# A change to a kernel

A Trainium2 kernel in raw Bass. Each change is traced through the code before it is run; then its result is given, and at the end why.

## The inputs

From the reference program:

~~~python
kernel_name = 'mk_gnn_resnorm_d2_gnn_r8_3b9643'
~~~

The reference program's inputs, by name, type and shape:

~~~text
x: float32 [6250, 48]
src: int32 [200000]
dst: int32 [200000]
edge_attr_40: float32 [200000, 40]
edge_weight: float32 [200000]
node_type_119: int32 [6250]
node_vec: float32 [6250]
L0_gnn_Wq: float32 [4, 48, 48]
L0_gnn_gq: float32 [4, 48]
L0_gnn_bq: float32 [4, 48]
L0_gnn_Wk: float32 [4, 48, 48]
L0_gnn_gk: float32 [4, 48]
L0_gnn_bk: float32 [4, 48]
L0_gnn_Wm: float32 [4, 48, 48]
L0_gnn_Wu: float32 [4, 96, 48]
L0_gnn_go: float32 [4, 48]
L0_gnn_bo: float32 [4, 48]
L0_gnn_F1W: float32 [40, 48]
L0_gnn_F1b: float32 [48]
L0_gnn_F2W: float32 [48, 48]
L0_gnn_F2b: float32 [48]
L0_gnn_gn: float32 [48]
L0_gnn_bn: float32 [48]
L0_gnn_emb: float32 [119, 32]
L0_gnn_adapt: float32 [32, 32]
~~~

## The kernel

This version passes the check below. Parts that the changes do not touch are left out, as marked.

~~~python
import concourse.bass as bass
import numpy as np
from concourse import mybir
from contextlib import ExitStack, contextmanager
F32 = mybir.dt.float32
BF16 = mybir.dt.bfloat16
F16 = mybir.dt.float16
I32 = mybir.dt.int32
ALU = mybir.AluOpType
ACT = mybir.ActivationFunctionType
AX = mybir.AxisListType.X
P = 128
N = 6250
E = 200000
H = 48
RBF = 40
LAYERS = 4
G = 32
# ... lines 19 to 22 left out
HI = -(-N // P)
NP = HI * P
# ... lines 25 to 28 left out
assert TURNS * ADJR == HI - 1
LASTN = N - (HI - 1) * P
GRP = 8
KE = -(-E // (P * GRP)) * GRP
# ... lines 33 to 35 left out
assert NG % RECR == 0
T = KE + HI - 1
TG = T // GRP
assert TG * GRP == T
# ... lines 40 to 42 left out
assert LEFT == 2
CHB = 4
CHUNKS = -(-T // P)
assert CHB * RK * GRP == P and (CHUNKS - 1) * CHB <= BODIES
TP = CHUNKS * P
PARS = 16 * 17
REC = RBF + H + 3
W0 = H + G + 1
W1 = H + 1
WK = 2 * H + 2
QW = 3 * H
UPG = 5
# ... lines 55 to 69 stand in the diff
class Steps:
    def __init__(self, eng, signal):
        self.eng, self.sem, self.base, self.k = eng, signal, 0, 0
    def __call__(self, ins):
# ... lines 74 to 83 left out
    def loop(self, n, per):
        base, k = self.base, self.k
        with self.eng.Fori(0, n) as i:
            self.base, self.k = base + k + i * per, 0
            yield i
            assert self.k == per, (self.k, per)
        self.base, self.k = base, k + n * per
def bc(ap, axis, n):
    a = ap.unsqueeze(axis)
    shape = list(a.shape)
    shape[axis] = n
    return a.to_broadcast(shape)
def build(nc, io, out):
    ctx = ExitStack()
    with ctx:
        def sem(name):
            return ctx.enter_context(nc.semaphore(name))
        def dram(name, shape, dt=F32):
            return nc.dram_tensor(name, shape, dt, kind="Internal").ap()
        def sbx(c):
            return lambda name, shape, dt=F32: c.enter_context(nc.sbuf_tensor(name, shape, dt))
        sb = sbx(ctx)
        recS = dram("recS", (P * T, REC))
        attD = dram("attD", (P, T, RBF))
        ohD = dram("ohD", (P, T * P), BF16)
        ohTD = dram("ohTD", (P, T * P), BF16)
        cellD = dram("cellD", (4, P * CW), I32)
        tileD = dram("tileD", (TP + P, 1), I32)
        uval = dram("uval", (UVN, 1))
# ... lines 113 to 120 stand in the diff
        iotai = sb("iotai", [P, P], I32)
        parti = sb("parti", [P, 1], I32)
        iota = sb("iota", [P, P])
        iota1 = sb("iota1", [P, P])
# ... lines 125 to 134 left out
        pick = sb("pick", [2 * GRP, GRP, P], BF16)
        epsc = sb("epsc", [P, 1])
        halfpi = sb("halfpi", [P, 1])
        nullK = sb("nullK", [1, WK])
# ... lines 139 to 144 stand in the diff
        f2w = sb("f2w", [H + 1, H])
        adapt = sb("adapt", [G, G])
        x0 = sb("x0", [P, HI, H])
        h = sb("h", [P, HI, H])
        mult = sb("mult", [P, HI])
        logm = sb("logm", [P, HI])
        dinv = sb("dinv", [P, HI])
        n1 = sb("n1", [P, HI])
        n2 = sb("n2", [P, HI])
        n3 = sb("n3", [P, HI])
        n4 = sb("n4", [P, HI])
        c1 = sb("c1", [P, 1])
        c2 = sb("c2", [P, 1])
        lasti = sb("lasti", [P, HI], I32)
        scratch = sb("scratch", [P, 4 * HI * H])
        cat = scratch[:, 0:2 * HI * H].rearrange("p (h c) -> p h c", c=2 * H)
        t0 = scratch[:, 0:HI * W0].rearrange("p (h c) -> p h c", c=W0)
        t1 = scratch[:, 2 * HI * H:3 * HI * H].rearrange("p (h c) -> p h c", c=H)
        t2 = scratch[:, 3 * HI * H:4 * HI * H].rearrange("p (h c) -> p h c", c=H)
        qs = scratch[:, 0:HI * QW // 2].bitcast(BF16).rearrange("p (h c) -> p h c", c=QW)
        es = scratch[:, 2 * HI * H:2 * HI * H + HI * QW // 2].bitcast(BF16).rearrange("p (h c) -> p h c", c=QW)
        stage = scratch[:, 0:P * QW // 2].bitcast(BF16)
        lists = sb("lists", [P, TP + T])
        idxT = lists[:, 0:TP].bitcast(I32)
        drop = lists[:, TP:TP + T]
        sums = lists[0:64 + H, 0:GA * P]
        keepT = sb("keepT", [P, T])
        qst = sb("qst", [P, 1], I32)
        stg = sb("stg", [P, RK, GRP], I32)
        st = sb("st", [P, 2, GRP, W1])
        ucar = sb("ucar", [P, 2])
        tslot = sb("tslot", [UPG, LAYERS * TG], I32)
        tnone = sb("tnone", [UPG, LAYERS * TG], I32)
        sort = ExitStack()
        sbs = sbx(sort)
        zero = sbs("zero", [P, T])
        rowi = [sbs(f"rowi{k}", [P, KE], I32) for k in range(2)]
        irow = sbs("irow", [P, T], I32)
        keyt = irow[:, 0:KE]
# ... lines 184 to 191 left out
        run = sbs("run", [HI, GRP + 1, HI])
# ... lines 193 to 210 left out
        cint = sbs("cint", [HI, HI], I32)
        cint1 = sbs("cint1", [HI, 1], I32)
        cs = sbs("cs", [HI, 4])
        tlb = sbs("tlb", [HI, P])
        cl4 = sbs("cl4", [HI, 4, HI], I32)
        clp = sbs("clp", [1, 4, UPAD], I32)
        cl = sbs("cl", [P, 4, CW], I32)
# ... lines 218 to 222 left out
        tci = sbs("tci", [P, CHUNKS + 1], I32)
# ... lines 224 to 227 left out
        ARENA = HI * (3 * H + WK)
        arena = sbl("arena", [P, ARENA])
        def part_of(lo, n):
            return arena[:, lo:lo + n]
        qkm = part_of(0, HI * 3 * H).rearrange("p (h c) -> p h c", c=3 * H)
        kt = part_of(HI * 3 * H, HI * WK).rearrange("p (h c) -> p h c", c=WK)
        Gk = part_of(0, RK * GRP * WK).rearrange("p (r s c) -> p r s c", r=RK, s=GRP)
        G0 = part_of(0, RK * GRP * W0).rearrange("p (r s c) -> p r s c", r=RK, s=GRP)
        at = RK * GRP * WK
        Qx = part_of(at, RK * GRP * QW // 2).bitcast(BF16).rearrange("p (r s c) -> p r s c", r=RK, s=GRP)
        at += RK * GRP * QW // 2
        prod = part_of(at, GRP * H).rearrange("p (s c) -> p s c", c=H)
        at += GRP * H
        xw = part_of(at, GRP * W1).rearrange("p (s c) -> p s c", c=W1)
        at += GRP * W1
        xr = part_of(at, GRP * W1).rearrange("p (s c) -> p s c", c=W1)
        at += GRP * W1
        xb = part_of(at, 3 * GRP * W1).bitcast(BF16).rearrange("p (q k s c) -> p q k s c", q=2, k=3, s=GRP)
        at += 3 * GRP * W1
        sA = part_of(at, HI * W1).rearrange("p (h c) -> p h c", c=W1)
        recL = part_of(at, RK * GRP * REC).rearrange("p (r s c) -> p r s c", r=RK, s=GRP)
# ... lines 249 to 254 stand in the diff
        assert 7 * UW <= ARENA and TP <= 2048 and 3 * 2048 <= ARENA
        att = sbl("att", [P, RK, GRP, RBF])
        oh4 = sbl("oh4", [P, RK, GRP, P], BF16)
        oh4T = sbl("oh4T", [P, RK, GRP, P], BF16)
        srcT = sbl("srcT", [P, TP])
        uvb = sbl("uvb", [P, UW])
        keepU = sbl("keepU", [P, UW])
        uS = sbl("uS", [P, UW], BF16)
        uD = sbl("uD", [P, UW], BF16)
        uix = sbl("uix", [P, UC], I32)
        udg = sbl("udg", [P, UC])
# ... lines 266 to 270 left out
        S = sbl("S", [P, 2, GRP])
# ... lines 272 to 283 left out
        adjr = sbw("adjr", [P, ADJR + 1, NP])
# ... lines 285 to 287 left out
        bank = [ctx.enter_context(nc.psum_tensor(f"bank{i}", [P, 512], F32)) for i in range(4)]
        class s:
# ... lines 290 to 313 left out
            ed_out = sem("ed_out")
            ed_ready = sem("ed_ready")
# ... lines 316 to 320 left out
            go = sem("go")
# ... lines 322 to 324 left out
            h_ready = sem("h_ready")
# ... lines 326 to 341 left out
            null = sem("null")
# ... lines 343 to 349 left out
            par = sem("par")
# ... lines 351 to 386 left out
            st_g = sem("st_g")
            st_out = [sem(f"st_out{q}") for q in range(2)]
            st_ready = sem("st_ready")
            std_ready = sem("std_ready")
# ... lines 391 to 397 stand in the diff
            u_T = sem("u_T")
            u_Tc = sem("u_Tc")
            u_done = sem("u_done")
# ... lines 401 to 404 left out
            ug = sem("ug")
            umarked = sem("umarked")
            ut_ready = sem("ut_ready")
            uv_ld = sem("uv_ld")
            var_ready = sem("var_ready")
# ... lines 410 to 414 left out
        recLi = recL.bitcast(I32)
        reci = rec[:, :, :, :].bitcast(I32)
# ... lines 417 to 419 left out
        edge_v = edgeD.rearrange("(c p) e -> p c e", p=P)
# ... lines 421 to 426 left out
        ea = io["edge_attr_40"]
        ea_v = ea[0:(P - 1) * KE].rearrange("(p t) c -> p t c", t=KE)
        ea_l = ea[E - KE:E].unsqueeze(0)
# ... lines 430 to 436 stand in the diff
            eng.dma_start(tile[0:P - 1, :], src[0:(P - 1) * KE].rearrange("(p t) -> p t", t=KE)).then_inc(signal, 16)
            eng.dma_start(tile[P - 1:P, :], src[E - KE:E].unsqueeze(0)).then_inc(signal, 16)
        def load_nodes(eng, tile, src, signal):
            spec = "(h p) c -> p h c" if len(src.shape) == 2 else "(h p) -> p h"
            eng.dma_start(tile[:, 0:HI - 1], src[0:(HI - 1) * P].rearrange(spec, p=P),
                          allow_slow_non_contiguous=len(src.shape) == 1).then_inc(signal, 16)
            eng.dma_start(tile[0:LASTN, HI - 1:HI], src[(HI - 1) * P:N].unsqueeze(1)).then_inc(signal, 16)
        @block.sync
        def _(sp):
# ... lines 446 to 448 left out
            for k, name in enumerate(("src", "dst")):
                load_edges(sp, rowi[k], io[name], s.keys)
            load_edges(sp, cw, io["edge_weight"], s.keys)
            load_nodes(sp, x0, io["x"], s.nodes)
            load_nodes(sp, mult, io["node_vec"], s.nodes)
            load_nodes(sp, zi, io["node_type_119"], s.nodes)
            sp.dma_start(f1w[:, :], io["L0_gnn_F1W"]).then_inc(s.par, 16)
            sp.dma_start(f1b[:, :], io["L0_gnn_F1b"].unsqueeze(1)).then_inc(s.par, 16)
            sp.dma_start(f2w[0:H, :], io["L0_gnn_F2W"]).then_inc(s.par, 16)
            sp.dma_start(f2w[H:H + 1, :], io["L0_gnn_F2b"].unsqueeze(0)).then_inc(s.par, 16)
            sp.dma_start(adapt[:, :], io["L0_gnn_adapt"]).then_inc(s.par, 16)
            for j, n in enumerate(("Wq", "Wk", "Wm")):
                sp.dma_start(wqkm[:, :, j * H:(j + 1) * H], io["L0_gnn_" + n].rearrange("l a b -> a l b")).then_inc(s.par, 16)
            sp.dma_start(wu[:, :, :], io["L0_gnn_Wu"].rearrange("l a b -> a l b")).then_inc(s.par, 16)
            for n, t in lnp.items():
                sp.dma_start(t[:, :, :], io["L0_gnn_" + n].unsqueeze(0).to_broadcast([P, LAYERS, H])).then_inc(s.par, 16)
            for n, t in lnn.items():
                sp.dma_start(t[:, :, :], io["L0_gnn_" + n].unsqueeze(0).unsqueeze(0).to_broadcast([P, 1, H])).then_inc(s.par, 16)
# ... lines 467 to 472 stand in the diff
                    sp.dma_start(rec[lo:hi, b, :, 0:RBF], ea_v[lo:hi, cols, :]).then_inc(s.rec_in[b], 16)
                sp.dma_start(rec[P - 1:P, b, :, 0:RBF], ea_l[:, cols, :]).then_inc(s.rec_in[b], 16)
            for b in range(RECR):
# ... lines 476 to 478 left out
            sp.dma_start(cellD[:, HI * HI:].unsqueeze(0), clp[:, :, :]).then_inc(s.cells_out, 16)
# ... lines 480 to 484 left out
            sp.dma_start(irow[:, :], tileD[0:T].rearrange("t a -> a t").to_broadcast([P, T])).then_inc(s.tile_ld, 16)
            def next_tiles(k):
                sp.dma_start(qst[:, :], tileD[bass.ds(P * k, P), :]).then_inc(s.qi_ld, 16)
            next_tiles(0)
            sp.wait_ge(s.t0_ready, 1)
            sp.dma_start(by_node(tab0), t0).then_inc(s.tab0_w, 16)
            sp.wait_ge(s.t0_ready, 2)
            sp.dma_start(tabQ.rearrange("h (p c) -> p h c", p=P), es).then_inc(s.tab0_w, 16)
# ... lines 493 to 498 left out
            def blocks_out(ps, k):
                sp.wait_ge(s.q_g, 16 * CHUNKS * ps + 16 * k + 16)
                sp.sem_inc(s.go, 1)
                sp.dma_start(Qexp[bass.ds(P * k, P), :], stage).then_inc(s.q_w, 16)
                next_tiles(k + 1)
            def load_q(ps, i, c, k):
                sp.wait_ge(s.q_w, 16 * CHUNKS * ps + 16 * k + 16)
                sp.sem_inc(s.go, 1)
                sp.dma_start(Qx[:, c, :, :], Qexp[bass.ds(GRP * (RK * i + c), GRP), :].rearrange("t (p c) -> p t c", p=P)).then_inc(s.qx_ld[c], 16)
            def load_l0(i, c):
                sp.dma_start(flat(recL[:, c, :, :]), rec_v[:, bass.ds(GRP * REC * (RK * i + c), GRP * REC)]).then_inc(s.rec_ld[c], 16)
# ... lines 510 to 530 left out
                        l0_beat(i, c, CHUNKS - 1)
            for k in range(2):
                sp.wait_ge(s.ed_cp, 2 * k + 2)
                lo, hi = (0, 8) if k == 0 else (8, CHUNKS)
# ... lines 535 to 540 stand in the diff
            with sp.Fori(0, LAYERS) as L:
                def load_ring(i, c):
                    tiles = GRP * (RK * i + c)
                    sp.dma_start(flat(att[:, c, :, :]), att_v[:, bass.ds(RBF * tiles, GRP * RBF)]).then_inc(s.ld[c], 16)
                    sp.dma_start(flat(oh4[:, c, :, :]), ohD[:, bass.ds(P * tiles, GRP * P)]).then_inc(s.ld[c], 16)
                    sp.dma_start(flat(oh4T[:, c, :, :]), ohTD[:, bass.ds(P * tiles, GRP * P)]).then_inc(s.ld[c], 16)
                def counts_out(i, c):
                    q = c % 2
                    for j in range(UPG):
                        slot = sp.value_load(tslot[j:j + 1, bass.ds(TG * L + RK * i + c, 1)], min_val=0, max_val=NP * HI + 2 * UPG)
                        if j == 0:
                            sp.wait_ge(s.cnt_done, TG * L + RK * i + c + 2)
                        sp.dma_start(adj[bass.ds(slot, P, HI), :], acc[:, UPG * q + j, :]).then_inc(s.cnt_out[q], 16)
                def beat(i, c, k):
                    if k is not None:
                        sp.wait_ge(s.pe_agg, TG * L + TG + RK * i + c)
                        sp.sem_inc(s.go, 1)
                        n = (c + RK - 1) // RK
                        load_ring(i + n, (c + RK - 1) % RK)
                        load_q(L + 1, i + n, (c + RK - 1) % RK, k)
# ... lines 561 to 575 stand in the diff
                with sp.Fori(0, CHUNKS - 1) as k:
                    for m in range(CHB):
                        for c in range(RK):
# ... lines 579 to 584 stand in the diff
                            beat(i, c, CHUNKS - 1 if RK * i + c + RK - 1 < TG else None)
            for q in range(2):
                sp.wait_ge(s.cnt_out[q], 1 + 16 * UPG * LAYERS * TG // 2)
            sp.wait_ge(s.px_ready, 1)
            with sp.Fori(0, STEPS) as L:
                def row(i, k):
                    sp.wait_ge(s.adj_used, HI * L + ADJR * i + k % ADJR + 1)
                    sp.dma_start(adjr[:, k, :], adj_v[bass.ds(ADJR * i + k % ADJR, 1), :, :].rearrange("i p c -> p (i c)")).then_inc(s.adj_in[k], 16)
                with sp.Fori(0, TURNS) as i:
                    for k in range(ADJR):
# ... lines 595 to 598 left out
            sp.dma_start(out[(HI - 1) * P:N].unsqueeze(1), h[0:LASTN, HI - 1:HI, :]).then_inc(s.stored, 16)
            sp.wait_ge(s.stored, 32)
        @block.gpsimd
        def _(pool):
# ... lines 603 to 605 left out
            for hi in range(HI):
                pool.indirect_dma_start(eb[:, hi, :], None, io["L0_gnn_emb"][:, :],
                                        bass.IndirectOffsetOnAxis(zi[:, hi:hi + 1], 0)).then_inc(s.emb_g, 16)
# ... lines 609 to 611 left out
            for w in range(CW):
                pool.indirect_dma_start(uval[:, :], bass.IndirectOffsetOnAxis(cl[:, 0, w:w + 1], 0),
                                        clf[:, 1, w:w + 1], None).then_inc(s.umarked, 16)
                pool.indirect_dma_start(udest[:, :], bass.IndirectOffsetOnAxis(cl[:, 2, w:w + 1], 0),
                                        cl[:, 3, w:w + 1], None).then_inc(s.umarked, 16)
            with pool.Fori(0, NG // RECR) as i:
                for b in range(RECR):
# ... lines 619 to 621 left out
                    for j in range(GRP):
                        pool.indirect_dma_start(recS[:, :], bass.IndirectOffsetOnAxis(pst[:, b, j:j + 1], 0),
                                                rec[:, b, j, :], None).then_inc(s.rec_out[b], 16)
            def blocks(ps, k):
                pool.wait_ge(s.qi_ld, 16 * CHUNKS * ps + 16 * k + 16)
                if not (isinstance(ps, int) and isinstance(k, int)):
                    pool.wait_ge(s.q_w, 16 * CHUNKS * ps + 16 * k)
                pool.sem_inc(s.go, 1)
                pool.indirect_dma_start(stage, None, tabQ[:, :], bass.IndirectOffsetOnAxis(qst[:, 0:1], 0)).then_inc(s.q_g, 16)
            def l0_beat(i, c):
                pool.wait_ge(s.rec_ld[c], 16 * i + 16)
                pool.sem_inc(s.go, 1)
                for j in range(GRP):
                    pool.indirect_dma_start(G0[:, c, j, :], None, tab0[:, :],
                                            bass.IndirectOffsetOnAxis(recLi[:, c, j, REC - 2:REC - 1], 0)).then_inc(s.gk_in[c], 16)
            def picks(ps):
                for q in range(2):
                    pool.wait_ge(s.st_out[q], 1 + 8 * TG * ps + 8 * TG)
                pool.sem_inc(s.go, 1)
# ... lines 641 to 648 stand in the diff
                            beat(CHB * k + m, c)
                        if m == 0:
                            blocks(ps, k + 1)
                for i in range(CHB * (CHUNKS - 1), BODIES + 1):
                    for c in range(RK):
# ... lines 654 to 662 stand in the diff
                    pool.sem_inc(s.go, 1)
# ... lines 664 to 679 stand in the diff
            act.sem_inc(s.rec_gate, 2)
            act.wait_ge(s.zero_set, 1)
            act.dma_start(uval.rearrange("(p t) a -> p (t a)", p=4), zero[0:4, 0:UVN // 4]).then_inc(s.zeroed, 16)
            act.dma_start(udest.rearrange("(p t) a -> p (t a)", p=4), zero[0:4, 0:UVN // 4].bitcast(I32)).then_inc(s.zeroed, 16)
            act.wait_ge(s.keys, 96)
            act.dma_start(recS.rearrange("(p r) c -> p (r c)", p=P).rearrange("p (a z) -> p a z", z=T),
                          bc(zero[:, :], 1, REC)).then_inc(s.zeroed, 16)
            act.wait_ge(s.dist_ready, 1)
            done(act, nc.scalar.activation(cw[:, :], cw[:, :], ACT.Sin, bias=halfpi[:, 0:1], scale=-float(np.pi) / 6.0), s.acts_ready, 1)
            act.wait_ge(s.mult_ready, 1)
            done(act, nc.scalar.activation(logm[:, :], logm[:, :], ACT.Ln), s.acts_ready, 2)
            act.wait_ge(s.deg_ready, 1)
            done(act, nc.scalar.activation(n4[:, :], n3[:, :], ACT.Sqrt), s.acts_ready, 3)
# ... lines 693 to 697 left out
            with act.Fori(0, NG // RECR) as i:
                for b in range(RECR):
# ... lines 700 to 706 left out
                    for m in range(2):
                        act.wait_ge(s.m_f1, 2 * g + m + 1)
                        nc.scalar.activation(hid[m][0:H, :], wide[1][0:H, 512 * m:512 * m + 512], ACT.Silu, bias=f1b[:, 0:1]).then_inc(s.m_hid, 1)
# ... lines 710 to 712 left out
            def state_out(ps, i, c):
                q, g = c % 2, RK * i + c
                act.wait_ge(s.st_ready, TG * ps + g + 1)
                act.dma_start(st_v[:, bass.ds(GRP * W1 * g, GRP * W1)], flat(st[:, q, :, :])).then_inc(s.st_out[q], 16)
            def turned_out(i, c):
# ... lines 718 to 720 left out
                act.dma_start(ohD[:, bass.ds(GRP * P * g, GRP * P)], flat(oh4[:, c, :, :])).then_inc(s.oh_out[c], 16)
                act.dma_start(att_v[:, bass.ds(GRP * RBF * g, GRP * RBF)].rearrange("p (s c) -> p s c", c=RBF), recL[:, c, :, 0:RBF]).then_inc(s.oh_out[c], 16)
                act.wait_ge(s.ot_cp, g + 1)
                act.dma_start(ohTD[:, bass.ds(GRP * P * g, GRP * P)], flat(oh4T[:, c, :, :])).then_inc(s.oh_out[c], 16)
# ... lines 725 to 748 left out
            def root(n):
                act.wait_ge(s.var_ready, n)
                done(act, nc.scalar.activation(n2[:, :], n1[:, :], ACT.Sqrt, bias=epsc[:, 0:1], scale=1.0 / H), s.std_ready, n)
            root(1)
            with act.Fori(0, LAYERS) as L:
# ... lines 754 to 760 left out
                def beat(i, c):
# ... lines 762 to 785 left out
            with act.Fori(0, STEPS) as L:
                act.wait_ge(s.g_ready, L + 1)
                def take(i, k):
                    act.wait_ge(s.adj_used, HI * L + ADJR * i + k % ADJR + 1)
                    nc.scalar.copy(blk[:, k, :], t1[:, bass.ds(ADJR * i + k % ADJR, 1), :].rearrange("p i c -> p (i c)")).then_inc(s.blk_ready, 1)
# ... lines 791 to 801 left out
        def _(pe):
# ... lines 803 to 824 left out
            pe.wait_ge(s.par, PARS)
# ... lines 826 to 897 left out
            def gather_up(ps, i, c):
                q = c % 2
                pe.wait_ge(s.lo_ready, TG * ps + RK * i + c + 1)
# ... lines 901 to 923 left out
            pe.wait_ge(s.ed_ready, 1)
# ... lines 925 to 932 left out
            with pe.Fori(0, LAYERS) as L:
                pe.wait_ge(s.ug, 16 * UC * L + 16 * UC)
# ... lines 935 to 939 left out
                pe.wait_ge(s.h_ready, L + 1)
# ... lines 941 to 963 left out
                def beat(i, c):
# ... lines 965 to 1048 left out
        def _(dve):
# ... lines 1050 to 1053 left out
            def tt(o, x, y, op):
                return V.tensor_tensor(o, x, y, op)
            def ts(o, x, a, b, op0, op1=None):
                return V.tensor_scalar(o, x, a, b, op0) if op1 is None else V.tensor_scalar(o, x, a, b, op0, op1)
            def stt(o, x, a, y, op0, op1):
                return V.scalar_tensor_tensor(o, x, a, y, op0, op1)
            def int_copy(o, i_):
                return V.tensor_scalar(o, i_, 0, None, ALU.add)
            done(dve, V.memset(zero[:], 0), s.zero_set, 1)
            v(V.memset(idxT, 0))
            for t in (x0, mult, zi, ones, zrow, cs):
                v(V.memset(t[:], 1 if t is ones else 0))
# ... lines 1066 to 1068 left out
            v(V.memset(halfpi[:], float(np.pi) / 2))
# ... lines 1070 to 1073 left out
            done(dve, V.memset(rec[:], 0), s.cleared, 1)
# ... lines 1075 to 1084 left out
            v(tt(pick[:, :, :], bc(ident[0:2 * GRP, 0:GRP], 2, P), bc(ident[0:2 * GRP, GRP:2 * GRP], 2, P), ALU.add))
            for t in khi:
                v(V.memset(t[:, KE:], 0))
            done(dve, V.tensor_copy(iotab[:], iota[:]), s.const_ready, 1)
            dve.wait_ge(s.keys, 96)
            v(ts(c1[:], part[:], float(P - 1), None, ALU.is_lt))
            v(ts(c2[:], c1[:], -float(NP - 1), float(NP - 1), ALU.mult, ALU.add))
            for k in range(2):
                v(ts(rowi[k][:, 0:PADS], rowi[k][:, 0:PADS], c1[:, 0:1], c2[:, 0:1], ALU.mult, ALU.add))
                v(ts(keyt, rowi[k][:], P - 1, None, ALU.bitwise_and))
# ... lines 1095 to 1100 stand in the diff
            def one_hot(o, keys, i, n):
                return tt(o, bc(keys[:, bass.ds(GRP * i, GRP)], 2, n), bc(iotab[:, 0:n], 1, GRP), ALU.is_equal)
            def count_hot(g, b):
                one_hot(ohl[b][:, :, :], klo[1], g, P)
# ... lines 1105 to 1116 left out
            done(dve, ts(logm[:], mult[:], 1.0, None, ALU.max), s.mult_ready, 1)
            dve.wait_ge(s.h_all, 2)
            v(V.tensor_copy(cnt[:, :], bank[2][0:HI, 0:HI]))
            v(V.tensor_reduce(cs[:, 0:1], cnt[:, :], AX, ALU.add))
            v(ts(cint1[:], cs[:, 0:1], float(P - 1), None, ALU.add))
            v(ts(cint1[:], cint1[:], 7, None, ALU.logical_shift_right))
            v(V.tensor_copy(cs[:, 0:1], cint1[:]))
            done(dve, ts(tlb[:, :], ones[0:HI, :], cs[:, 0:1], None, ALU.mult), s.cnt_ready, 1)
            v(ts(n3[:], bank[1][:, 0:HI], 1.0, None, ALU.add))
            dve.sem_inc(s.deg_ready, 1)
            v(V.tensor_tensor_scan(cf[0][:, :], cnt[:, :], zrow[:, :], 0.0, ALU.add, ALU.add))
            v(tt(cf[0][:, :], cf[0][:, :], cnt[:, :], ALU.subtract))
            dve.wait_ge(s.pre_mm, 1)
            v(ts(cs[:, 1:2], bank[0][0:HI, 0:1], float(P), None, ALU.mult))
# ... lines 1131 to 1134 left out
            v(ts(ci[0][:, :], cint[:, :], 7, None, ALU.logical_shift_right))
            v(V.tensor_copy(cf[1][:, :], ci[0][:, :]))
            v(stt(cint[:, :], run[:, 0, :], float(P - 1), cnt[:, :], ALU.add, ALU.add))
            v(ts(ci[0][:, :], cint[:, :], 7, None, ALU.logical_shift_right))
# ... lines 1139 to 1174 left out
            v(stt(es[:, :, 2 * H:2 * H + G], es[:, :, H:H + G], -1.0, er[:, :, :], ALU.mult, ALU.add))
            dve.wait_ge(s.e_done, NNT)
            dve.sem_inc(s.t0_ready, 2)
            with v.loop(NG // RECR, RECR * (GRP + 8)) as i:
                for b in range(RECR):
                    g, o = RECR * i + b, b % 2
                    cols = bass.ds(GRP * g, GRP)
# ... lines 1182 to 1185 left out
                    v(stt(runlo[:, :, :], runhi[:, :, :], -PART, run[:, 0:GRP, :], ALU.mult, ALU.add))
                    dve.wait_ge(s.rk_eq, g + 1)
                    tt(eqm[:, :, :], wide[0][:, :].rearrange("p (j e) -> p j e", e=P), bc(triu[:, :], 1, GRP), ALU.mult).then_inc(s.rk_eqm, 1)
# ... lines 1189 to 1193 left out
                    v(V.tensor_reduce(posf[:, :], gsel, AX, ALU.add))
                    dve.wait_ge(s.rec_in[b], 48 * (i + 1))
                    v(V.tensor_copy(posi[:, 0, :], posf[:, :]))
                    k = v.start(ts(posi[:, 1, :], posi[:, 0, :], 7, None, ALU.logical_shift_right))
                    v(ts(posi[:, 0, :], posi[:, 0, :], P - 1, None, ALU.bitwise_and))
                    v.after(k)
                    v(stt(pst[:, b, :], posi[:, 0, :], T, posi[:, 1, :], ALU.mult, ALU.add))
                    ts(rec[:, b, :, REC - 3], cw[:, cols], 1.0, None, ALU.mult)
                    int_copy(reci[:, b, :, REC - 2], rowi[1][:, cols])
# ... lines 1203 to 1208 left out
            v(ts(c1[:], part[:], float(T), -float(P * T + 1), ALU.mult, ALU.add))
            v(ts(lf[1][:, :], teb[:, :], c1[:, 0:1], None, ALU.add))
            v(tt(lf[1][:, :], lf[1][:, :], lf[0][:, :], ALU.mult))
            done(dve, ts(lasti[:, :], lf[1][:, :], float(P * T), None, ALU.add), s.lists_ready, 1)
# ... lines 1213 to 1219 stand in the diff
            def l0_hot(i, c):
                g = RK * i + c
                tiles = bass.ds(GRP * g, GRP)
# ... lines 1223 to 1225 left out
                tt(oh4[:, c, :, :], bc(recL[:, c, :, REC - 1], 2, P), bc(iota1[:, :], 1, GRP), ALU.is_equal).then_inc(s.oh_ready, 1)
                int_copy(idxT[:, tiles], recLi[:, c, :, REC - 2])
                ts(srcT[:, tiles], recL[:, c, :, REC - 1], 0.0, None, ALU.add)
            def state(ps, i, c, fade):
                g, q = RK * i + c, c % 2
                dve.wait_ge(s.pe_agg, TG * ps + g + 1)
                dve.wait_ge(s.st_out[q], 1 + 8 * TG * ps + 16 * (2 * i + c // 2))
                if not (isinstance(ps, int) and isinstance(g, int) and g == 0):
                    dve.wait_ge(s.st_ready, TG * ps + g)
                for j in range(GRP):
                    prev = st[:, q, j - 1, :] if j else st[:, 1 - q, GRP - 1, :]
                    last = stt(st[:, q, j, :], prev, fade(j), bank[3][:, j * W1:(j + 1) * W1], ALU.mult, ALU.add)
# ... lines 1238 to 1240 left out
            def l0_state(i, c):
                g = RK * i + c
                state(0, i, c, lambda j: keepT[:, bass.ds(GRP * g + j, 1)])
            def split_low(at, c):
                q = c % 2
                dve.wait_ge(s.hi_ready, at)
                stt(xr, xb[:, q, 0, :, :], -1.0, xw, ALU.mult, ALU.add).then_inc(s.r_ready, 1)
                dve.wait_ge(s.mid_ready, at)
                stt(xb[:, q, 2, :, :], xb[:, q, 1, :, :], -1.0, xr, ALU.mult, ALU.add).then_inc(s.lo_ready, 1)
            def before(i, c):
                return (i, c - 1) if c else (i - 1, RK - 1)
            def l0_beat(i, c):
                g = RK * i + c
                rg, g0 = recL[:, c, :, :], G0[:, c, :, :]
                bq = bank[c % 2][:, 0:GRP * H].rearrange("p (s c) -> p s c", c=H)
                dve.wait_ge(s.gk_in[c], 16 * GRP * i + 16 * GRP)
                dve.wait_ge(s.pe_q, g + 1)
                v(tt(prod[:, :, 0:G], g0[:, :, H:H + G], bq[:, :, 0:G], ALU.mult))
                v(V.tensor_reduce(s0[:, :], prod[:, :, 0:G], AX, ALU.add))
                v(tt(prod, rg[:, :, RBF:RBF + H], bc(s0[:, :], 2, H), ALU.add))
                k = v.start(tt(cmul[:, :], rg[:, :, REC - 3], g0[:, :, W0 - 1], ALU.mult))
                v(tt(prod, prod, g0[:, :, 0:H], ALU.mult))
                v.after(k)
                V.tensor_copy(xw[:, :, 0:1], g0[:, :, W0 - 1:W0])
                tt(xw[:, :, 1:W1], prod, bc(cmul[:, :], 2, H), ALU.mult).then_inc(s.x_ready, 1)
# ... lines 1266 to 1273 left out
            with v.loop(BODIES - 1, RK * (5 + GRP - 1)) as i:
                for c in range(RK):
                    l0_beat(i + 1, c)
# ... lines 1277 to 1283 stand in the diff
                V.tensor_copy(edB[k][:, 0:n, 0:P], wide[0][:, 0:n * P].rearrange("p (c e) -> p c e", e=P)).then_inc(s.ed_cp, 1)
                V.tensor_copy(edB[k][:, 0:n, P:2 * P], wide[1][:, 0:n * P].rearrange("p (c e) -> p c e", e=P)).then_inc(s.ed_cp, 1)
            dve.wait_ge(s.dest_ld, 16)
            v(ts(tnone[:, :], tslot[:, :], 0, None, ALU.is_equal))
            v(ts(c1[:], part[:], float(NP * HI + 1), None, ALU.add))
            for q in range(2):
                v(ts(c2[:], c1[:], float(UPG * q), None, ALU.add))
                side = tnone[:, :].rearrange("u (g q) -> u g q", q=2)[:, :, q]
                v(ts(side, side, c2[0:UPG, 0:1], -1.0, ALU.mult, ALU.add))
# ... lines 1293 to 1326 stand in the diff
                v(ts(uj.bitcast(I32), ui.bitcast(I32), P - 1, None, ALU.bitwise_and))
                v(ts(ui.bitcast(I32), ui.bitcast(I32), 7, None, ALU.logical_shift_right))
                v(V.tensor_copy(uf, uj.bitcast(I32)))
                v(V.tensor_tensor_scan(ut, keepU[:, :], uf, ucar[:, 0:1], ALU.mult, ALU.add))
                v(V.tensor_copy(ucar[:, 0:1], ut[:, UL - 1:UL]))
                v(ts(uJ, ut, float(P), 1.0 - P, ALU.mult, ALU.add))
                v(tt(uf, ui.bitcast(I32), keepU[:, :], ALU.add))
                v(V.tensor_tensor_scan(ut, keepU[:, :], uf, ucar[:, 1:2], ALU.mult, ALU.add))
                v(V.tensor_copy(ucar[:, 1:2], ut[:, UL - 1:UL]))
                v(ts(ut, ut, float(T - 1), None, ALU.min))
# ... lines 1337 to 1359 stand in the diff
                v(V.memset(st[:, 1, GRP - 1, :], 0))
                v(V.memset(Mh[:, 0:1], -BIG))
                for c in range(RK):
                    next_index(L, 0, c)
            def next_index(L, i, c):
                int_copy(stg[:, c, :], idxT[:, bass.ds(GRP * (RK * i + c), GRP)]).then_inc(s.gk_free, 1)
            def fade(L, i, c):
                state(L + 1, i, c, lambda j: Ex[:, c % 2, GRP + j:GRP + j + 1])
            def beat(L, i, c):
# ... lines 1369 to 1371 left out
                bq = bank[q][:, 0:GRP * H].rearrange("p (s c) -> p s c", c=H)
# ... lines 1373 to 1375 left out
                a = v.start(stt(prod[:, :, 0:RBF], att[:, c, :, :], 0.1, k[:, :, 0:RBF], ALU.mult, ALU.add))
                b = v.start(tt(prod[:, :, RBF:H], k[:, :, RBF:H], bq[:, :, RBF:H], ALU.mult))
                v.after(a)
                v(tt(prod[:, :, 0:RBF], prod[:, :, 0:RBF], bq[:, :, 0:RBF], ALU.mult))
                v(V.tensor_reduce(s0[:, :], prod, AX, ALU.add))
                v(tt(S[:, q, :], s0[:, :], k[:, :, H], ALU.add))
                v(V.tensor_copy(ss[:, 0:GRP], S[:, q, :]))
                stt(ss[:, GRP:2 * GRP], ss[:, 0:GRP], -1.0, S[:, q, :], ALU.mult, ALU.add).then_inc(s.s_split, 1)
                u = bass.ds(UPG * g, UPG)
                tt(ohs[:, :, :], bc(uS[:, u], 2, P), bc(iotab1[:, :], 1, UPG), ALU.is_equal)
                tt(ohd[:, :, :], bc(uD[:, u], 2, P), bc(iotab[:, :], 1, UPG), ALU.is_equal).then_inc(s.u_oh, 1)
                M = Mh[:, GRP * c + 1:GRP * c + GRP + 1]
                tiles = bass.ds(GRP * g, GRP)
                dve.wait_ge(s.pe_sel, w + 1)
                v(V.tensor_reduce(mg[:, :], wide[0][:, :].rearrange("p (s e) -> p s e", e=P), AX, ALU.max))
# ... lines 1391 to 1394 left out
                stt(NM[:, 1, :], NM[:, 0, :], -1.0, M, ALU.mult, ALU.subtract).then_inc(s.m_split, 1)
                v.after(b)
                v.start(tt(D[:, q, GRP:], m8[:, :], M, ALU.subtract))
# ... lines 1398 to 1402 left out
                for j in range(UPG):
                    prev = acc[:, UPG * q + j - 1, :] if j else acc[:, UPG * (1 - q) + UPG - 1, :]
                    last = stt(acc[:, UPG * q + j, :], prev, keepU[:, bass.ds(UPG * g + j, 1)], wide[1][:, j * P:(j + 1) * P], ALU.mult, ALU.add)
# ... lines 1406 to 1413 left out
                tt(xw, k[:, :, H + 1:WK], bc(Ex[:, q, 0:GRP], 2, W1), ALU.mult).then_inc(s.xp_ready, 1)
                next_index(L, i + 1, c)
                split_low(w + TG + 1, c)
            def finish_layer(L):
                dve.wait_ge(s.st_g, (16 * HI) * L + 32 * HI)
                v(V.tensor_copy(cat[:, :, 0:H], h[:, :, :]))
                v(ts(n1[:, :], sA[:, :, 0], 1e-10, None, ALU.add))
                v(V.reciprocal(n4[:, :], n1[:, :]))
                done(dve, tt(cat[:, :, H:2 * H], sA[:, :, 1:W1], bc(n4[:, :], 2, H), ALU.mult), s.cat_ready, L + 1)
                for g, (lo, hi) in enumerate(NT):
                    dve.wait_ge(s.u_mm, NNT * L + g + 1)
                    z = bank[2 + g % 2][:, 0:(hi - lo) * H].rearrange("p (j c) -> p j c", c=H)
                    V.tensor_copy(t1[:, lo:hi, :], z).then_inc(s.u_done, 1)
                dve.wait_ge(s.u_done, NNT * L + NNT)
                v(stt(t1, t1, 0.01, t1, ALU.mult, ALU.max))
# ... lines 1429 to 1435 stand in the diff
                dve.sem_inc(s.go, 1)
                for c in range(RK):
                    beat(L, 0, c)
                with v.loop(BODIES - 1, RK * per + 1) as i:
                    for c in range(RK):
                        beat(L, i + 1, c)
# ... lines 1442 to 1447 stand in the diff
            v(V.tensor_copy(cat[:, :, 0:H], h[:, :, :]))
            done(dve, ts(cat[:, :, H:2 * H], h[:, :, :], ALPHA, None, ALU.mult), s.px_ready, 1)
            with v.loop(STEPS, 2 + len(turns)) as L:
                done(dve, tt(t1, h[:, :, :], bc(dinv[:, :], 2, H), ALU.mult), s.g_ready, L + 1)
                for q, (lo, hi) in enumerate(turns):
                    dve.wait_ge(s.prop_T, len(turns) * L + q + 1)
                    v(tt(t2[:, lo:hi, :], propT[q][:, 0:(hi - lo) * H].rearrange("p (j c) -> p j c", c=H), t1[:, lo:hi, :], ALU.add))
                v(tt(t2, t2, bc(dinv[:, :], 2, H), ALU.mult))
                v(stt(h[:, :, :], t2, RING, cat[:, :, H:2 * H], ALU.mult, ALU.add))
            v(tt(t1, cat[:, :, 0:H], h[:, :, :], ALU.add))
            layer_norm(h[:, :, :], t1, 3 * LAYERS + 3, signal=s.result, value=1)
def kernel(**inputs):
# ... lines 1460 to 1463 left out
    for name, value in inputs.items():
        a = np.ascontiguousarray(value)
# ... lines 1466 to 1471 left out
~~~

## The check

Each version is built for the chip and then run in the instruction-level simulator with its race detector on. The run must end, and the outputs must be finite and agree with the reference within bounds. A version can fail by a data race, a semaphore race, a deadlock, NaN or inf, wrong values, a read of memory that it has not written, or a refusal by the build. The simulator fills memory that was never written with NaN and refuses most reads of bytes that still belong to an earlier tile.

## Change 1, to the kernel above

~~~diff
--- before.py
+++ after.py
@@ -55,15 +55,17 @@
 UL = TG * UPG
 UC = -(-UL // P)
 assert LAYERS * UL >= HI * HI + T - HI
-UVN = 4 * 1056
+UVN = 4 * 1312
 CW = -(-HI * HI // P)
 UPAD = P * CW - HI * HI
-assert (LAYERS - 1) * UL + UC * P + 2 * UPAD <= UVN
+assert LAYERS * UL + UC * P + 2 * UPAD <= UVN
 PART = 16.0
 assert P * T < PART * 2 ** 16
 BIG = 1e30
 NT = [(a, min(a + 3, HI)) for a in range(0, HI, 3)]
 NNT = len(NT)
+SLOTS = 64
+assert HI < SLOTS
 def done(eng, ins, signal, value):
     ins.then_inc(signal, 1)
     eng.wait_ge(signal, value)
@@ -113,8 +115,8 @@
         udest = dram("udest", (UVN, 1), I32)
         edgeD = dram("edgeD", (TP, 2 * P))
         adj = dram("adj", ((HI + 1) * P * HI, P))
-        tab0 = dram("tab0", (NP + 1, W0))
-        tabK = dram("tabK", (NP + 1, WK))
+        tab0 = dram("tab0", (P * SLOTS, W0))
+        tabK = dram("tabK", (P * SLOTS, WK))
         tabQ = dram("tabQ", (HI, P * QW), BF16)
         Qexp = dram("Qexp", (TP, P * QW), BF16)
         stD = dram("stD", (P * T + 1, W1))
@@ -139,6 +141,7 @@
         lnp = {n: sb(f"p_{n}", [P, LAYERS, H]) for n in ("gq", "bq", "gk", "bk", "go", "bo")}
         lnn = {n: sb(f"p_{n}", [P, 1, H]) for n in ("gn", "bn")}
         wqkm = sb("wqkm", [H, LAYERS, 3 * H])
+        wmean = sb("wmean", [H, LAYERS])
         wu = sb("wu", [2 * H, LAYERS, H])
         f1w = sb("f1w", [RBF, H])
         f1b = sb("f1b", [H, 1])
@@ -249,6 +252,7 @@
         assert at + max(HI * W1, RK * GRP * REC) <= ARENA
         edT = part_of(0, TP)
         edB = [part_of(2048 * (k + 1), 2048).rearrange("p (c e) -> p c e", e=2 * P) for k in range(2)]
+        edS = [part_of(2048 * (k + 1), TP) for k in range(2)]
         UW = UC * P
         ui, uj, uf, ut, uJ = (part_of(UW * k, UW) for k in range(5))
         ust = part_of(5 * UW, 2 * UW).rearrange("p (c e) -> p c e", e=2 * P)
@@ -391,7 +395,8 @@
             stored = sem("stored")
             t0_ready = sem("t0_ready")
             tab0_w = sem("tab0_w")
-            tab_w = sem("tab_w")
+            tabK_w = sem("tabK_w")
+            tabQ_w = sem("tabQ_w")
             tile_ld = sem("tile_ld")
             tile_out = sem("tile_out")
             tiles_ready = sem("tiles_ready")
@@ -430,7 +435,7 @@
         HG = HI * GRP
         uses = [BODIES + (1 if c < LEFT else 0) for c in range(RK)]
         def by_node(ap):
-            return ap[1:NP + 1].rearrange("(h p) c -> p h c", p=P)
+            return ap.rearrange("(p h) c -> p h c", p=P)[:, 1:HI + 1, :]
         def flat(ap):
             return ap.rearrange("p s c -> p (s c)")
         def load_edges(eng, tile, src, signal):
@@ -467,6 +472,10 @@
             sp.dma_start(tab0[0:1, :], zero[0:1, 0:W0]).then_inc(s.null, 16)
             sp.dma_start(stD[P * T:P * T + 1, :], zero[0:1, 0:W1]).then_inc(s.null, 16)
             sp.dma_start(tabK[0:1, :], nullK[:, :]).then_inc(s.null, 16)
+            for t, w in ((tab0, W0), (tabK, WK)):
+                gaps = t[HI + 1:HI + 1 + (P - 1) * SLOTS].rearrange("(p s) c -> p s c", s=SLOTS)[:, 0:SLOTS - HI, :]
+                sp.dma_start(gaps, zero[0:P - 1, 0:(SLOTS - HI) * w].rearrange("p (s c) -> p s c", c=w)).then_inc(s.null, 16)
+                sp.dma_start(t[(P - 1) * SLOTS + HI + 1:].unsqueeze(0), zero[0:1, 0:(SLOTS - HI - 1) * w].rearrange("p (s c) -> p s c", c=w)).then_inc(s.null, 16)
             def load_rec(b, g):
                 cols = bass.ds(GRP * g, GRP)
                 for lo, hi in ((0, 112), (112, P - 1)):
@@ -535,6 +544,9 @@
                 sp.dma_start(edge_v[:, lo:hi, :], edB[k][:, 0:hi - lo, :]).then_inc(s.ed_out, 16)
             sp.wait_ge(s.umarked, 16 * 2 * CW)
             sp.dma_start(tslot[:, :], udest[0:LAYERS * UL].rearrange("(i q) a -> q (i a)", q=UPG), allow_slow_non_contiguous=True).then_inc(s.dest_ld, 16)
+            def load_units(L):
+                sp.dma_start(uvb[:, :], uval[bass.ds(UL * L, UW), :].rearrange("u a -> a u").to_broadcast([P, UW])).then_inc(s.uv_ld, 16)
+            load_units(0)
             for c in range(RK):
                 sp.wait_ge(s.oh_out[c], 48 * uses[c])
             sp.wait_ge(s.slots_ready, 1)
@@ -561,15 +573,14 @@
                     counts_out(i, c)
                 sp.wait_ge(s.pe_agg, TG * L + TG)
                 sp.sem_inc(s.go, 1)
-                sp.dma_start(uvb[:, :], uval[bass.ds(UL * L, UW), :].rearrange("u a -> a u").to_broadcast([P, UW])).then_inc(s.uv_ld, 16)
                 for c in range(RK - 1):
                     load_ring(0, c)
                 sp.wait_ge(s.q_ready, L + 1)
                 sp.sem_inc(s.go, 1)
-                sp.dma_start(tabQ.rearrange("h (p c) -> p h c", p=P), qs).then_inc(s.tab_w, 16)
+                sp.dma_start(tabQ.rearrange("h (p c) -> p h c", p=P), qs).then_inc(s.tabQ_w, 16)
                 sp.wait_ge(s.k_ready, L + 1)
                 sp.sem_inc(s.go, 1)
-                sp.dma_start(by_node(tabK), kt).then_inc(s.tab_w, 16)
+                sp.dma_start(by_node(tabK), kt).then_inc(s.tabK_w, 16)
                 blocks_out(L + 1, 0)
                 for c in range(RK - 1):
                     load_q(L + 1, 0, c, 0)
@@ -579,6 +590,9 @@
                             beat(CHB * k + m, c, k + 1 if m == CHB - 1 and c else k)
                         if m == CHB - 2:
                             blocks_out(L + 1, k + 1)
+                sp.wait_ge(s.ut_ready, L + 1)
+                sp.sem_inc(s.go, 1)
+                load_units(L + 1)
                 for i in range(CHB * (CHUNKS - 1), BODIES + 1):
                     for c in range(RK):
                         if RK * i + c < TG:
@@ -641,8 +655,11 @@
                 for hi in range(HI):
                     pool.indirect_dma_start(sA[:, hi, :], None, stD[:, :],
                                             bass.IndirectOffsetOnAxis(lasti[:, hi:hi + 1], 0)).then_inc(s.st_g, 16)
-            def groups(ps, beat):
+            def groups(ps, beat, L=None):
                 blocks(ps, 0)
+                if L is not None:
+                    pool.wait_ge(s.tabK_w, 16 * L + 16)
+                    pool.sem_inc(s.go, 1)
                 with pool.Fori(0, CHUNKS - 1) as k:
                     for m in range(CHB):
                         for c in range(RK):
@@ -654,9 +671,17 @@
                         if RK * i + c < TG:
                             beat(i, c)
             pool.wait_ge(s.tab0_w, 32)
-            pool.wait_ge(s.null, 48)
+            pool.wait_ge(s.null, 112)
             groups(0, l0_beat)
             picks(0)
+            def unit_edges(L):
+                pool.wait_ge(s.ut_ready, L + 1)
+                pool.sem_inc(s.go, 1)
+                for k in range(UC):
+                    pool.indirect_dma_start(ust[:, k, :], None, edgeD[:, :],
+                                            bass.IndirectOffsetOnAxis(uix[:, k:k + 1], 0)).then_inc(s.ug, 16)
+            pool.wait_ge(s.ed_out, 32)
+            unit_edges(0)
             with pool.Fori(0, LAYERS) as L:
                 def beat(i, c):
                     pool.wait_ge(s.gk_free, (TG + RK) * L + RK * i + c + 1)
@@ -664,16 +689,11 @@
                     for j in range(GRP):
                         pool.indirect_dma_start(Gk[:, c, j, :], None, tabK[:, :],
                                                 bass.IndirectOffsetOnAxis(stg[:, c, j:j + 1], 0)).then_inc(s.gk_in[c], 16)
-                pool.wait_ge(s.ut_ready, L + 1)
-                pool.wait_ge(s.ed_out, 32)
+                pool.wait_ge(s.tabQ_w, 16 * L + 16)
                 pool.sem_inc(s.go, 1)
-                for k in range(UC):
-                    pool.indirect_dma_start(ust[:, k, :], None, edgeD[:, :],
-                                            bass.IndirectOffsetOnAxis(uix[:, k:k + 1], 0)).then_inc(s.ug, 16)
-                pool.wait_ge(s.tab_w, 32 * L + 32)
-                pool.sem_inc(s.go, 1)
-                groups(L + 1, beat)
+                groups(L + 1, beat, L)
                 picks(L + 1)
+                unit_edges(L + 1)
         @block.scalar
         def _(act):
             act.sem_inc(s.prop_cp, 1)
@@ -1095,6 +1115,8 @@
                 v(V.tensor_copy(klo[k][:], keyt))
                 v(ts(keyt, rowi[k][:], 7, None, ALU.logical_shift_right))
                 v(V.tensor_copy(khi[k][:, 0:KE], keyt))
+            v(ts(rowi[1][:], rowi[1][:], P - 1, None, ALU.bitwise_and))
+            v(stt(rowi[1][:], rowi[1][:], SLOTS, keyt, ALU.mult, ALU.add))
             v(ts(rowi[1][:], rowi[1][:], 1, None, ALU.add))
             v(ts(within[:, :], cw[:], 6.0, None, ALU.is_lt))
             done(dve, ts(cw[:], cw[:], 6.0, None, ALU.min), s.dist_ready, 1)
@@ -1213,7 +1235,7 @@
             for b in range(RECR):
                 dve.wait_ge(s.rec_out[b], 16 * GRP * (NG // RECR))
             dve.wait_ge(s.zeroed, 48)
-            dve.wait_ge(s.null, 48)
+            dve.wait_ge(s.null, 112)
             dve.wait_ge(s.tab0_w, 32)
             v(V.memset(st[:, 1, GRP - 1, :], 0))
             v(V.memset(srcT[:], 0))
@@ -1277,7 +1299,10 @@
             for c in range(LEFT):
                 l0_beat(BODIES, c)
             l0_state(BODIES, LEFT - 1)
-            done(dve, V.tensor_copy(edT, idxT), s.ed_ready, 1)
+            v(ts(edS[0].bitcast(I32), idxT, SLOTS - 1, None, ALU.bitwise_and))
+            v(ts(edS[1].bitcast(I32), idxT, 6, None, ALU.logical_shift_right))
+            v(stt(edT, edS[0].bitcast(I32), float(P), edS[1].bitcast(I32), ALU.mult, ALU.add))
+            done(dve, ts(edT, edT, 1.0 - P, None, ALU.add), s.ed_ready, 1)
             for k in range(2):
                 n = 8 if k == 0 else CHUNKS - 8
                 dve.wait_ge(s.ed_T, k + 1)
@@ -1293,34 +1318,7 @@
             done(dve, tt(tslot[:, :], tslot[:, :], tnone[:, :], ALU.add), s.slots_ready, 1)
             v(V.memset(acc[:], 0))
             v(V.memset(ucar[:], 0))
-            def layer_norm(o, x, n, gain=None, bias=None, signal=None, value=None):
-                v(V.tensor_reduce(n1[:, :], x, AX, ALU.add))
-                v(ts(n1[:, :], n1[:, :], 1.0 / H, None, ALU.mult))
-                v(tt(t2, x, bc(n1[:, :], 2, H), ALU.subtract))
-                v(tt(o, t2, t2, ALU.mult))
-                done(dve, V.tensor_reduce(n1[:, :], o, AX, ALU.add), s.var_ready, n)
-                dve.wait_ge(s.std_ready, n)
-                v(V.reciprocal(n3[:, :], n2[:, :]))
-                last = tt(o, t2, bc(n3[:, :], 2, H), ALU.mult)
-                if gain is not None:
-                    v(last)
-                    v(tt(o, o, gain, ALU.mult))
-                    last = tt(o, o, bias, ALU.add)
-                if signal is None:
-                    v(last)
-                else:
-                    done(dve, last, signal, value)
-            def all_nodes(p):
-                return p.to_broadcast([P, HI, H])
-            dve.wait_ge(s.st_g, 16 * HI)
-            dve.wait_ge(s.ed_out, 32)
-            dve.wait_ge(s.par, PARS)
-            v(ts(n1[:, :], sA[:, :, 0], 1e-8, None, ALU.max))
-            v(V.reciprocal(n4[:, :], n1[:, :]))
-            v(tt(t1, sA[:, :, 1:W1], bc(n4[:, :], 2, H), ALU.mult))
-            v(tt(t1, t1, x0[:, :, :], ALU.add))
-            layer_norm(h[:, :, :], t1, 1, all_nodes(lnn["gn"][:, :, :]), all_nodes(lnn["bn"][:, :, :]), s.h_ready, 1)
-            def units(L):
+            def unit_lists(L):
                 dve.wait_ge(s.uv_ld, 16 * L + 16)
                 v(V.tensor_copy(ui.bitcast(I32), uvb[:, :]))
                 v(ts(keepU[:, :], uvb[:, :], 0.0, None, ALU.is_equal))
@@ -1337,23 +1335,60 @@
                 v(tt(uf.rearrange("p (c e) -> p c e", e=P), ut.rearrange("p (c e) -> p c e", e=P), bc(ident[:, :], 1, UC), ALU.mult))
                 v(V.tensor_reduce(udg[:, :], uf.rearrange("p (c e) -> p c e", e=P), AX, ALU.add))
                 done(dve, V.tensor_copy(uix[:, :], udg[:, :]), s.ut_ready, L + 1)
+            def unit_edges(L):
                 dve.wait_ge(s.u_turn, L + 1)
                 v(V.tensor_copy(uS[:, :], wide[1][:, :]))
                 v(tt(uD[:, :], wide[0][:, :], uJ, ALU.subtract))
+            unit_lists(0)
+            def layer_norm(o, x, n, gain=None, bias=None, signal=None, value=None):
+                v(V.tensor_reduce(n1[:, :], x, AX, ALU.add))
+                v(ts(n1[:, :], n1[:, :], 1.0 / H, None, ALU.mult))
+                v(tt(t2, x, bc(n1[:, :], 2, H), ALU.subtract))
+                scaled(o, t2, n, gain, bias, signal, value)
+            def scaled(o, t2, n, gain=None, bias=None, signal=None, value=None):
+                v(tt(o, t2, t2, ALU.mult))
+                done(dve, V.tensor_reduce(n1[:, :], o, AX, ALU.add), s.var_ready, n)
+                dve.wait_ge(s.std_ready, n)
+                v(V.reciprocal(n3[:, :], n2[:, :]))
+                last = tt(o, t2, bc(n3[:, :], 2, H), ALU.mult)
+                if gain is not None:
+                    v(last)
+                    v(tt(o, o, gain, ALU.mult))
+                    last = tt(o, o, bias, ALU.add)
+                if signal is None:
+                    v(last)
+                else:
+                    done(dve, last, signal, value)
+            dve.wait_ge(s.par, PARS)
+            for k in range(2):
+                w = wqkm[:, :, k * H:(k + 1) * H]
+                v(V.tensor_reduce(wmean[:, :], w, AX, ALU.add))
+                v(ts(wmean[:, :], wmean[:, :], 1.0 / H, None, ALU.mult))
+                v(tt(w, w, bc(wmean[:, :], 2, H), ALU.subtract))
+            def all_nodes(p):
+                return p.to_broadcast([P, HI, H])
+            dve.wait_ge(s.st_g, 16 * HI)
+            dve.wait_ge(s.ed_out, 32)
+            dve.wait_ge(s.par, PARS)
+            v(ts(n1[:, :], sA[:, :, 0], 1e-8, None, ALU.max))
+            v(V.reciprocal(n4[:, :], n1[:, :]))
+            v(tt(t1, sA[:, :, 1:W1], bc(n4[:, :], 2, H), ALU.mult))
+            v(tt(t1, t1, x0[:, :, :], ALU.add))
+            layer_norm(h[:, :, :], t1, 1, all_nodes(lnn["gn"][:, :, :]), all_nodes(lnn["bn"][:, :, :]), s.h_ready, 1)
             def layer(L):
                 def par(n):
                     return all_nodes(lnp[n][:, bass.ds(L, 1), :])
-                units(L)
+                unit_edges(L)
                 for g, (lo, hi) in enumerate(NT):
                     dve.wait_ge(s.p_mm, NNT * L + g + 1)
                     V.tensor_copy(qkm[:, lo:hi, :], bank[2 + g % 2][:, 0:(hi - lo) * 3 * H].rearrange("p (j c) -> p j c", c=3 * H)).then_inc(s.p_done, 1)
                 dve.wait_ge(s.p_done, NNT * L + NNT)
-                layer_norm(qkm[:, :, 0:H], qkm[:, :, 0:H], 3 * L + 2, par("gq"), par("bq"))
-                v(V.tensor_copy(qs[:, :, 0:H], qkm[:, :, 0:H]))
-                v(stt(t1, qs[:, :, 0:H], -1.0, qkm[:, :, 0:H], ALU.mult, ALU.add))
+                scaled(t1, qkm[:, :, 0:H], 3 * L + 2, par("gq"), par("bq"))
+                v(V.tensor_copy(qs[:, :, 0:H], t1))
+                v(stt(t1, qs[:, :, 0:H], -1.0, t1, ALU.mult, ALU.add))
                 v(V.tensor_copy(qs[:, :, H:2 * H], t1))
                 done(dve, stt(qs[:, :, 2 * H:3 * H], qs[:, :, H:2 * H], -1.0, t1, ALU.mult, ALU.add), s.q_ready, L + 1)
-                layer_norm(kt[:, :, 0:H], qkm[:, :, H:2 * H], 3 * L + 3, par("gk"), par("bk"))
+                scaled(kt[:, :, 0:H], qkm[:, :, H:2 * H], 3 * L + 3, par("gk"), par("bk"))
                 v(V.tensor_copy(kt[:, :, H:H + 1], logm[:, :].unsqueeze(2)))
                 v(ts(kt[:, :, H + 1:H + 2], logm[:, :].unsqueeze(2), 0.0, 1.0, ALU.mult, ALU.add))
                 done(dve, V.tensor_copy(kt[:, :, H + 2:WK], qkm[:, :, 2 * H:3 * H]), s.k_ready, L + 1)
@@ -1429,7 +1464,7 @@
                 v(tt(t1, t1, h[:, :, :], ALU.add))
                 layer_norm(h[:, :, :], t1, 3 * L + 4, all_nodes(lnp["go"][:, bass.ds(L, 1), :]),
                            all_nodes(lnp["bo"][:, bass.ds(L, 1), :]), s.h_ready, L + 2)
-            around = 184
+            around = 178
             per = 11 + GRP - 1 + UPG - 1
             with v.loop(LAYERS, (BODIES - 1) * (RK * per + 1) + around) as L:
                 layer(L)
@@ -1442,6 +1477,7 @@
                 for c in range(LEFT):
                     beat(L, BODIES, c)
                 fade(L, BODIES, LEFT - 1)
+                unit_lists(L + 1)
                 finish_layer(L)
             v(tt(t1, x0[:, :, :], h[:, :, :], ALU.add))
             layer_norm(h[:, :, :], t1, 3 * LAYERS + 2)
~~~

### Trace

1. Hunks in order.
- Constants: `UVN` 4224 to 5248, its assert, `SLOTS = 64`.
- DRAM `tab0`, `tabK` become 8192 rows.
- New SBUF tile `wmean`.
- `edS` views at arena columns 2048 and 4096.
- Semaphore `tab_w` splits into `tabK_w`, `tabQ_w`.
- `by_node` addresses row p*64 + h + 1.
- Four DMAs zero table gaps on `null`.
- SP: `load_units(0)` before the layer loop, `load_units(L + 1)` inside it.
- Pool: split table waits, `null` at 112, `unit_edges` before the loop and at each layer's end.
- DVE: destination keys in slot form, `null` at 112, `edT` decoded through `edS`, `units` split into `unit_lists` and `unit_edges`, `scaled`, weight centring, `around` 178, `unit_lists(L + 1)` before `finish_layer`.

2. Sizes. HI=49, NP=6272, KE=1568, T=1616, TG=202, RK=4, BODIES=50, CHUNKS=13, TP=1664. UL=1010, UC=8, UW=1024, CW=19, UPAD=31. The new assert gives 4040+1024+62 = 5126 <= 5248. Loading at L+1=4 reads rows 4040 to 5063, inside `uval`. Zeroing takes `zero[0:4, 0:1312]`, inside 1616 columns. These bounds close.

3. Are all table rows written? `by_node` writes slots 1 to 49 of each 64. Gap rows begin at 50: 127 groups with stride 64 and 15 rows each cover slots 50 to 63 and the next slot 0. The final piece is 8178 to 8191, 14 rows. Row 0 has its own DMA. The widest source is 15*98 = 1470 columns of `zero`. Three old and four new DMAs give 7*16 = 112, matching both printed waits. Whether an omitted line waits on `null` at another value is not visible.

4. Do the keys match? For node h*128+p, `keyt` holds h after the k=1 trip, so `rowi[1]` becomes p*64+h+1. The pad node 6271 maps to 127*64+49 = 8177, a written row. Values stay far below 2^24, so fp32 arithmetic is exact. Decoding gives `& 63` = h+1 and `>> 6` = p, then (h+1)*128+p+1-128 = h*128+p+1, the old value. A null entry becomes -127 instead of 0, but its source is 0 and `ohs` compares with `iotab1`, which starts at 1, so it contributes nothing. Values hold.

5. Arena map in fp32 columns: Gk 0-3136, Qx 3136-5440, prod 5440-5824, xw, xr and xb to 7784, sA from 7784, recL 7784-10696. `edS[0]` is 2048-3712 and `edS[1]` 4096-5760. Could PE still read Qx there? Every `l0_beat` has `dve.wait_ge(s.pe_q, g + 1)`, including the last g=201, and the final state waits on `pe_agg`. DVE itself consumed G0 and prod. The `edS` writes close.

6. Now the moved `unit_lists(0)`. SP runs `sp.wait_ge(s.ed_cp, 2 * k + 2)` and issues `sp.dma_start(edge_v[:, lo:hi, :], edB[k]...)` with `s.ed_out`. `edB[0]` is 2048-4095 and `edB[1]` starts at 4096; five chunks reach 5376. SP next waits for `umarked`, issues the `tslot` load on `dest_ld`, and issues `load_units(0)` on `uv_ld`. It has no wait on `ed_out` between them.
   DVE, after its copies into edB, waits for `dest_ld` 16, builds `tslot`, clears `acc` and `ucar`, then enters `unit_lists(0)`. Its first wait is `dve.wait_ge(s.uv_ld, 16 * L + 16)`, value 16. It writes ui at 0-1023 and uj at 1024-2047, which are free since `ed_T` reached 2. Then `v(V.tensor_copy(uf, uj.bitcast(I32)))` writes 2048-3071; ut writes 3072-4095 and uJ writes 4096-5119.

7. What orders those writes after the DMA reads of edB? The old code had `dve.wait_ge(s.ed_out, 32)` before `layer(0)`, hence before `units(0)`. In the new order that line still exists, but after `unit_lists(0)` and the weight centring. Pool's `pool.wait_ge(s.ed_out, 32)` guards only its gather, which itself needs `ut_ready` from the finished list.
   Could `uv_ld` or `dest_ld` imply `ed_out`, being later DMAs from SP? The Trainium skill's page on DMA bandwidth and descriptors says completion is not FIFO per issuing engine, and that the usable ordering is each DMA's own completion semaphore. The loads have different shapes and destinations, so they need not use the same engines. `umarked` comes from Pool's scatters and does not depend on `ed_out`. Nothing orders the read of `edB[0]` against the write of uf; likewise `edB[1]` against uJ.

8. Is the `ed_out` transfer perhaps ordered through another printed wait? `slots_ready`, the `v` counters and `oh_out` concern other data. `ed_cp` orders DVE's copy before the DMA, the opposite direction. The suspicion stands as an unordered read and write of the same SBUF bytes.

9. Remaining places. `load_units(L + 1)` waits for `ut_ready` L+1, after `unit_lists(L)` has read `uvb`. In the loop, `unit_lists(L + 1)` follows the final fade, so Gk and Qx are finished; uJ at 4096-5119 survives `finish_layer` and is read by `unit_edges` before qkm is written. `tabQ_w` and `tabK_w` each gain 16 per layer, matching 16L+16. `around` loses three counted operations for each of two norms, 184 to 178.

10. Weight centring subtracts the output-column mean, equal to centring q and k. PE uses those projections after `h_ready`, signalled later by DVE. These values close.

11. Last trip: Pool runs `unit_edges(4)`, gathering into ust at 5120-7167. The printed waits on `ug` end at the L=3 value, 16*8*4 = 512, while the total becomes 640. If `adjr` reuses that memory, this is a second unordered pair; its placement is in omitted lines, so it stays possible only.

12. Weighing: arithmetic, tables and counts agree, and no cyclic wait appears. The step 7 overlap is present on every schedule as a missing ordering, in code before the first layer. The forecast is a race report between the edB store to `edgeD` and DVE's write to uf.

Verdict before the run: it fails with a data race (chance of passing: 6 in 100).

### Result

The version failed with a data race.

~~~text
RaceCondition: Single-core race (core 0)
WRITE(adjr) without proper synchronization with prior op WRITE(arena) that updates ug to 528, but this WRITE only waited on ug >= 512. Both are SDMA packets (numbered per (queue, engine) ring, over the whole run, in the order their producers registered them): prior is packets on SWDGE queue 0 (qPoolDynamic) engines 0,1,2,3,4,5,6,7,8,9,10,11,12,13,14,15 (#10077 on engine 0); current is packets on HWDGE queue of SP (qSPDynamicHW) engines 0,1,2,3,4,5,6,7,8,9,10,11,12,13,14,15 (#8454 on engine 0): different DMA queues, and nothing but a waited semaphore orders packets across queues. Remedy: wait t [cut]
Prior Instruction I-6232 :  PL DMACopy out=[dt.float32@arena_set+5120:[[11858, 128], [1, 256]]] in=[dt.float32@edgeD_set:[[256, 1664], [1, 256]], dt.int32@uix_set:[[8, 128], [1, 1]], R[Pool_last_index_6230]] queue=qPoolDynamic mode=Copy oob_is_err=True cce_op=AluOpType.bypass single_packet=False ant_dge_precooked=False  update:S[ug]+=16
Current Instruction I-3929 :  SP DMACopy out=[dt.float32@adjr_set:[[25088, 128], [1, 6272]], R64[SP_bcreg0_lo:SP_bcreg0_hi]] in=[dt.float32@adj_set:R[SP_tmp_3927][[6272, 128], [1, 6272]], R64[SP_bcreg0_lo:SP_bcreg0_hi]] queue=qSPDynamicHW mode=Copy oob_is_err=True cce_op=AluOpType.bypass single_packet=False ant_dge_precooked=True  update:S[adj_in0]+=16
~~~

## Trying a fix

Step 11 found this fault. `unit_edges(4)` makes `ug` 513 to 640; the message's prior gather reaches 528, writing `ust` at arena column 5120, while the SP row load into `adjr` only knows 512. SP must wait for all 640 before its first `adjr` load.

~~~diff
--- before.py
+++ after.py
@@ -601,4 +601,5 @@
                 sp.wait_ge(s.cnt_out[q], 1 + 16 * UPG * LAYERS * TG // 2)
             sp.wait_ge(s.px_ready, 1)
+            sp.wait_ge(s.ug, 16 * UC * (LAYERS + 1))
             with sp.Fori(0, STEPS) as L:
                 def row(i, k):
~~~

The five rounds of eight gathers give exactly 640, and the last needs no SP action behind the new wait: `load_units(4)` and the last beats' loads and stores are already issued, so no cycle arises. The overlap of step 7 should be safe: `load_units(0)` follows the `edB` stores on the same SP rings, and its writes come after their reads; both span 128 partitions. Left-out users of the reused memory and numerical results not yet compared remain the risk, a modest one. Chance of passing: 87 in 100.

The patched version passed the check.

The run confirms that waiting for all five rounds removes the reported race, and the values agreed; the patched version was not run on a chip. The wait cures the fault. It gives up only the overlap of the fifth gather round with the first `adjr` load, which shared bytes forbid. The unused fifth round remains; mending `unit_edges(L + 1)` so that it skips the last layer is another place, but no run tested that.

## Why change 1 failed

Across queues only a waited semaphore orders packets, as the message says; the Trainium skill's DMA page likewise makes the completion semaphore the author's ordering. Before the change four batches ended at the last count that PE waits for, and SP's order likely reached back through that wait. A chip is exposed too: a late gather could overwrite adjacency data. Whether it would be late is not run.

The trace in hindsight. The outcome was reached by a wrong cause: steps 7, 8 and 12 blamed the `edB` stores against `uf`.

Step 7, "they need not use the same engines", is false. The edge stores and `load_units(0)` all have 128 as slowest dim on both sides, so k=16 on the same queue. Within one ring a later packet's write comes after an earlier packet's read. Thus `uv_ld` at 16 shows that both stores have read `edB`, and step 7's "Nothing orders the read" falls.

Step 8, "stands as an unordered read and write", is false likewise, as is step 12's "present on every schedule". The patched version keeps those lines and passed.

Step 11 held the real fault but called it "possible only" because placement lines are omitted. The result settles that doubt.

To carry over. When a prefetch moves to the end of a loop body, count its extra last trip, and check that whoever reuses the destination memory after the loop is ordered after that trip, by its own wait for the new total or through an engine that has waited for it.
